# Two-layer graph attention kernel: rearranged dense-tile schedule, prefetch of the residual input, later output store, and the low half of the second softmax moved to GpSimd

A Trainium2 kernel in raw Bass, reviewed for correctness before it was run.

## The reference

~~~python
import numpy as np
import jax
import jax.numpy as jnp
def _softmax(x, axis=-1):
    return jax.nn.softmax(x, axis=axis)
def _gelu(x):
    return jax.nn.gelu(x, approximate=True)
def _silu(x):
    return jax.nn.silu(x)
def _sigmoid(x):
    return jax.nn.sigmoid(x)
def _layernorm(x, axis=-1, eps=1e-05):
    m = jnp.mean(x, axis=axis, keepdims=True)
    v = jnp.var(x, axis=axis, keepdims=True)
    return (x - m) / jnp.sqrt(v + eps)
def _scatter_add(tgt, idx, src, axis=0):
    return tgt.at[idx].add(src)
def _segment_sum(src, seg, n):
    return jax.ops.segment_sum(src, seg, n)
kernel_name = 'mk_adj_preln_d2_adj_r2_e89660'
def setup_inputs(seed: int=0):
    np.random.seed(seed)
    _w = jnp.asarray
    def _rec_inputs():
        import jax
        import jax.numpy as jnp
        _gk = jax.random.key(seed)
        x = 7.22e-05 + 1 * jax.random.normal(jax.random.fold_in(_gk, 1), (32, 256, 512), jnp.float32)
        _w = (1.0 + jnp.arange(256, dtype=jnp.float32)) ** (-0.5)
        _w = _w / _w.mean()
        _pij = jnp.clip(0.015625 * _w[:, None] * _w[None, :], 0.0, 1.0)
        _a = jax.random.uniform(jax.random.fold_in(_gk, 2), (32, 256, 256)) < _pij
        _a = jnp.logical_or(_a, jnp.eye(256, dtype=bool))
        adj = _a.astype(jnp.int32)
        return (x, adj)
    x, adj = _rec_inputs()
    def _L0_gnn_setup():
        import jax, jax.numpy as jnp
        import numpy as np
        import math
        D_MODEL = 512
        N_HEADS = 16
        D_HEAD = D_MODEL // N_HEADS
        B, S = (4, 1024)
        key = jax.random.key(seed)
        ks = jax.random.split(key, 10)
        x = jax.random.normal(ks[0], (B, S, D_MODEL), dtype=jnp.float32)
        mask = jax.random.randint(ks[1], (B, S, S), 0, 2, dtype=jnp.int32)
        eye = jnp.eye(S, dtype=jnp.int32)[None]
        mask = jnp.maximum(mask, eye)
        std = 1.0 / math.sqrt(D_MODEL)
        Wq = jax.random.normal(ks[2], (D_MODEL, D_MODEL), dtype=jnp.float32) * std
        Wk = jax.random.normal(ks[3], (D_MODEL, D_MODEL), dtype=jnp.float32) * std
        Wv = jax.random.normal(ks[4], (D_MODEL, D_MODEL), dtype=jnp.float32) * std
        Wo = jax.random.normal(ks[5], (D_MODEL, D_MODEL), dtype=jnp.float32) * std
        bq = jnp.zeros((D_MODEL,), dtype=jnp.float32)
        bk = jnp.zeros((D_MODEL,), dtype=jnp.float32)
        bv = jnp.zeros((D_MODEL,), dtype=jnp.float32)
        bo = jnp.zeros((D_MODEL,), dtype=jnp.float32)
        return {'x': x, 'mask': mask, 'Wq': Wq, 'bq': bq, 'Wk': Wk, 'bk': bk, 'Wv': Wv, 'bv': bv, 'Wo': Wo, 'bo': bo}
    _L0_gnn_all = _L0_gnn_setup()
    _L0_gnn_in = {k: v for k, v in _L0_gnn_all.items() if k in ('Wq', 'bq', 'Wk', 'bk', 'Wv', 'bv', 'Wo', 'bo')}
    del _L0_gnn_all
    def _L1_gnn_setup():
        import jax, jax.numpy as jnp
        import numpy as np
        IN_DIM = 512
        OUT_DIM = 512
        BATCH = 128
        NUM_OBJS = 100
        key = jax.random.key(seed)
        k1, k2, k3, k4, k5 = jax.random.split(key, 5)
        stdv = 1.0 / np.sqrt(OUT_DIM)
        feature = jax.random.normal(k1, (BATCH, NUM_OBJS, IN_DIM), dtype=jnp.float32)
        graph = jax.random.randint(k2, (BATCH, NUM_OBJS, NUM_OBJS), 0, 2, dtype=jnp.int32)
        weight = jax.random.uniform(k3, (IN_DIM, OUT_DIM), dtype=jnp.float32, minval=-stdv, maxval=stdv)
        wq = jax.random.uniform(k4, (IN_DIM, OUT_DIM), dtype=jnp.float32, minval=-stdv, maxval=stdv)
        wk = jax.random.uniform(k5, (IN_DIM, OUT_DIM), dtype=jnp.float32, minval=-stdv, maxval=stdv)
        return {'feature': feature, 'graph': graph, 'weight': weight, 'wq': wq, 'wk': wk}
    _L1_gnn_all = _L1_gnn_setup()
    _L1_gnn_in = {k: v for k, v in _L1_gnn_all.items() if k in ('weight', 'wq', 'wk')}
    del _L1_gnn_all
    return {'x': x, 'adj': adj, 'L0_gnn_Wq': _L0_gnn_in['Wq'], 'L0_gnn_bq': _L0_gnn_in['bq'], 'L0_gnn_Wk': _L0_gnn_in['Wk'], 'L0_gnn_bk': _L0_gnn_in['bk'], 'L0_gnn_Wv': _L0_gnn_in['Wv'], 'L0_gnn_bv': _L0_gnn_in['bv'], 'L0_gnn_Wo': _L0_gnn_in['Wo'], 'L0_gnn_bo': _L0_gnn_in['bo'], 'L1_gnn_weight': _L1_gnn_in['weight'], 'L1_gnn_wq': _L1_gnn_in['wq'], 'L1_gnn_wk': _L1_gnn_in['wk']}
def reference(x, adj, L0_gnn_Wq, L0_gnn_bq, L0_gnn_Wk, L0_gnn_bk, L0_gnn_Wv, L0_gnn_bv, L0_gnn_Wo, L0_gnn_bo, L1_gnn_weight, L1_gnn_wq, L1_gnn_wk):
    import jax
    import jax.numpy as jnp
    def _L0_gnn_ref(x, mask, Wq, bq, Wk, bk, Wv, bv, Wo, bo):
        import jax, jax.numpy as jnp
        import numpy as np
        import math
        D_MODEL = 512
        N_HEADS = 16
        D_HEAD = D_MODEL // N_HEADS
        B, S = (4, 1024)
        b, s, _ = x.shape
        scale = 1.0 / math.sqrt(D_HEAD)
        def heads(t):
            return t.reshape(b, s, N_HEADS, D_HEAD).transpose(0, 2, 1, 3)
        q = heads(x @ Wq + bq)
        k = heads(x @ Wk + bk)
        v = heads(x @ Wv + bv)
        scores = jnp.einsum('bhqd,bhkd->bhqk', q, k) * scale
        scores = jnp.where(mask[:, None] == 0, -jnp.inf, scores)
        attn = jax.nn.softmax(scores, axis=-1)
        out = jnp.einsum('bhqk,bhkd->bhqd', attn, v)
        out = out.transpose(0, 2, 1, 3).reshape(b, s, D_MODEL)
        return out @ Wo + bo
    def _L1_gnn_ref(feature, graph, weight, wq, wk):
        import jax, jax.numpy as jnp
        import numpy as np
        IN_DIM = 512
        OUT_DIM = 512
        BATCH = 128
        NUM_OBJS = 100
        output = jnp.einsum('bni,io->bno', feature, weight)
        q = jnp.einsum('bni,io->bno', feature, wq)
        k = jnp.einsum('bni,io->bno', feature, wk)
        alpha = jnp.einsum('bno,bmo->bnm', q, k)
        alpha = jnp.maximum(alpha, 0.0) * (graph != 0).astype(alpha.dtype)
        alpha = jax.nn.softmax(alpha, axis=1)
        return jnp.einsum('bnm,bmo->bno', alpha, output)
    h = jnp.maximum(_layernorm(x, axis=-1), 0.0)
    x = x + _L0_gnn_ref(h, adj, L0_gnn_Wq, L0_gnn_bq, L0_gnn_Wk, L0_gnn_bk, L0_gnn_Wv, L0_gnn_bv, L0_gnn_Wo, L0_gnn_bo)
    h = jnp.maximum(_layernorm(x, axis=-1), 0.0)
    x = x + _L1_gnn_ref(h, adj, L1_gnn_weight, L1_gnn_wq, L1_gnn_wk)
    return x
_drawn_inputs = setup_inputs
def setup_inputs(seed=0):
    import zlib
    import numpy as np
    out = dict(_drawn_inputs(seed))
    spreads = {'L0_gnn_bq': (0.0, 0.641),
     'L0_gnn_bk': (0.0, 0.8),
     'L0_gnn_bv': (0.0, 0.1),
     'L0_gnn_bo': (0.0, 0.1)}
    factors = {}
    for name, (base, spread) in spreads.items():
        noise = np.random.default_rng([zlib.crc32(name.encode()), seed]).standard_normal(out[name].shape)
        drawn = base * np.exp(spread * noise) if base else spread * noise
        out[name] = jnp.asarray(drawn.astype(out[name].dtype))
    for name, factor in factors.items():
        out[name] = (out[name] * factor).astype(out[name].dtype)
    return out
~~~

## The kernel before

This version passed the check below.

Parts that the change does not touch are left out, as marked.

~~~python
import concourse.bass as bass
from concourse import mybir
from contextlib import ExitStack
BATCH, NODES, DIM, HEADS = 32, 256, 512, 16
HEAD = DIM // HEADS
P = 128
KT = DIM // P
QT = NODES // P
GROUP = P // HEAD
VCOLS = 2 * HEAD + 1
VPITCH = VCOLS + 1
SCALE = HEAD ** -0.5
EPS = 1e-5
FAR = 3.0e38
RSQRT_SEED = 0x5F3759DF
NEWTON_ROUNDS = 3
TOP_EXPONENT = 5
BIAS_ROOM = 2.0 ** -8
E_LIFT = 2.0 ** 13
NSTEPS = (4 + 4 * NEWTON_ROUNDS, 2 + 3 * NEWTON_ROUNDS)
DENSE = [
    ["qk2a"],
    ["ot1", "qk2b"],
    ["wo0a", "wo0b"],
    ["wo1"],
    ["qk3"],
    ["v1", "h2_0", "h2_1"],
    ["h1_0", "h1_1", "g0"],
    ["g1"],
    ["hw0"],
    ["qk0"],
    ["al"],
    ["v0a"],
    ["hw1"],
    ["v0b", "av0"],
    ["av1", "qk1a"],
    ["ot0", "qk1b"],
]
RING = 3
AHEAD = 2
def tile(name):
    return name.rstrip("ab")
def step_of(name):
    return next(s for s, names in enumerate(DENSE) if name in names or name + "b" in names)
ORDER = [name for step in DENSE for name in step if not name.endswith("b")]
assert len(ORDER) % RING == 0 and len(DENSE) == HEADS
BANK = {tile(name): i % RING for i, name in enumerate(ORDER)}
ROLE = {"v1": 0, "ot1": -1, "qk2": 0, "wo0": -1, "wo1": -1, "qk3": 0, "h2_0": -1, "h2_1": -1,
        "hw0": -1, "g0": -1, "g1": -1, "h1_0": 1, "h1_1": 1, "hw1": -1, "qk0": 1, "al": -1,
        "av0": -1, "av1": -1, "qk1": 1, "ot0": 0, "v0": 1}
for name in ORDER:
    if name.endswith("a"):
        first = next(s for s, names in enumerate(DENSE) if name in names)
        ROLE[name] = ROLE[tile(name)] + (first > step_of(tile(name)))
        ROLE[tile(name) + "b"] = ROLE[tile(name)]
AL_STEP = step_of("al")
FULL_STEP = step_of("v1")
STATS1, VAR1, NORM1 = (8, 9), 9, 12
VAR2, NORM2 = 4, 5
X1_STEP, KEEP_STEP, FAR_STEP = 1, 3, 10
FINAL = (14, 15)
SPARE = [tile(name) for name in ORDER if tile(name) in ("hw0", "hw1", "g0", "g1", "al", "av0")]
LOADS = ("wq", "wk", "wv", "wk1_t", "wq1_t", "wo", "w1")
FIRST, EARLY = 4, 6
SPLIT_ORDER = ("wq", "wk", "wv", "wo", "w1", "wm")
TOP_STEP = 5
LAST_SCALE_STEP = step_of(SPARE[-1])
assert LAST_SCALE_STEP == 13 and len(SPARE) == KT + 2 and TOP_STEP + 4 < LAST_SCALE_STEP
def count(graph, per_graph, k):
    return graph * per_graph + (k + 1)
def started(graph):
    return not (isinstance(graph, int) and graph < 0)
def bank_before(name, t):
    at, shift = ORDER.index(name), 0
    while True:
        at -= RING
        if at < 0:
            at, shift = at + len(ORDER), shift - 1
        other = ORDER[at]
        graph = t + shift + ROLE[other]
        if t + shift == 0 and tile(other) in SPARE:
            return other, -1 - t
        if t + shift < -1:
# ... lines 84 to 86 left out
def two_layers(nc, x, adj, adj_t, wq, wk, wv, wo, bq, bk, bv, bo, w1, wq1_t, wk1_t, out):
    f32 = mybir.dt.float32
    bf16, f16, i32 = mybir.dt.bfloat16, mybir.dt.float16, mybir.dt.int32
    ALU, ACT, AX = mybir.AluOpType, mybir.ActivationFunctionType, mybir.AxisListType
# ... lines 91 to 95 left out
    with ctx:
        def sb(name, shape, dt):
            return ctx.enter_context(nc.sbuf_tensor(name, shape, dt))
        def bank(name):
            return ctx.enter_context(nc.psum_tensor(name, [P, 512], f32))
        def sem(name):
            return ctx.enter_context(nc.semaphore(name))
        WH = {n: sb(f"{n}_hi", [P, KT, DIM], f16) for n in SPLIT_ORDER}
        WL = {n: sb(f"{n}_lo", [P, KT, DIM], f16) for n in SPLIT_ORDER}
# ... lines 105 to 117 left out
        undo_out = sb("undo_out", [P, 1], f32)
        undo_final = sb("undo_final", [P, 1], f32)
        bias_q = sb("bias_q", [P, KT], f32)
        bias_k = sb("bias_k", [P, KT], f32)
        bias_v = sb("bias_v", [P, KT], f32)
        out_bias = sb("out_bias", [P, DIM], f32)
        xa = sb("xa", [P, QT, DIM], f32)
        x1 = sb("x1", [P, QT, DIM], f32)
        xo = sb("xo", [P, QT, DIM], f32)
        adj_in = sb("adj_in", [P, QT, NODES], i32)
        adjt_in = sb("adjt_in", [P, QT, NODES], i32)
        far_next = sb("far_next", [P, QT, NODES], bf16)
        far = sb("far", [P, QT, NODES], bf16)
        keep = sb("keep", [P, QT, NODES], bf16)
        h1H = sb("h1_hi", [P, KT, NODES], f16)
        h1L = sb("h1_lo", [P, KT, NODES], f16)
        stage = sb("stage", [P, 2, 4, NODES], f16)
        stack = sb("stack", [P, 2, GROUP, 2, NODES], f16)
        val = sb("val", [P, QT, HEADS, VPITCH], f16)
# ... lines 137 to 175 left out
        merged, merged_out = sem("merged"), sem("merged_out")
        top_ok, top_back = sem("top_ok"), sem("top_back")
        spread_ok, scale_back = sem("spread_ok"), sem("scale_back")
        scaled, scale_step = sem("scaled"), sem("scale_step")
        mm = {n: sem(f"mm_{n}") for n in
              ("h1", "qk", "v", "score", "turn", "pv", "ot", "wo", "h2", "g", "al", "hw", "av")}
        hi = {n: sem(f"hi_{n}") for n in ("h1", "qk", "v", "p", "ot", "h2", "g", "e", "hw")}
        exped, l1_exped = sem("exped"), sem("l1_exped")
        lo = {n: sem(f"lo_{n}") for n in ("h1", "qk", "v", "p", "ot", "h2", "g", "e", "hw")}
        masked, summed = sem("masked"), sem("summed")
        added, l1_masked, l1_maxed, l1_rcped, final = (
            sem("added"), sem("l1_masked"), sem("l1_maxed"), sem("l1_rcped"), sem("final"))
        stat = [sem("stat1"), sem("stat2")]
        var_ok = [sem("var_ok1"), sem("var_ok2")]
        normed = [sem("normed1"), sem("normed2")]
        far_ok, weighed = sem("far_ok"), sem("weighed")
        head_ok = sem("head_ok")
        l1_topped, l1_summed = sem("l1_topped"), sem("l1_summed")
        nstep = [sem("nstep1"), sem("nstep2")]
        dve_settled, pool_settled = sem("dve_settled"), sem("pool_settled")
        x1_ok, keep_ok, far_next_ok = sem("x1_ok"), sem("keep_ok"), sem("far_next_ok")
        RELEASE = {"v1": (lo["v"], 2, 1), "v0": (lo["v"], 2, 0),
                   "ot0": (lo["ot"], 2, 0), "ot1": (lo["ot"], 2, 1),
                   "wo0": (added, 2, 0), "wo1": (added, 2, 1),
                   "h1_0": (lo["h1"], 2, 0), "h1_1": (lo["h1"], 2, 1),
                   "h2_0": (lo["h2"], 2, 0), "h2_1": (lo["h2"], 2, 1),
                   "g0": (lo["g"], 2, 0), "g1": (lo["g"], 2, 1), "al": (l1_masked, 1, 0),
                   "hw0": (lo["hw"], 2, 0), "hw1": (lo["hw"], 2, 1),
                   "av0": (weighed, 2, 0), "av1": (weighed, 2, 1),
                   "qk0": (lo["qk"], 4, 0), "qk1": (lo["qk"], 4, 1),
                   "qk2": (lo["qk"], 4, 2), "qk3": (lo["qk"], 4, 3)}
        SOURCE = {"wq": wq, "wk": wk, "wv": wv, "wo": wo, "w1": w1, "wk1_t": wk1_t, "wq1_t": wq1_t}
# ... lines 208 to 219 left out
        block = ctx.enter_context(nc.Block())
        def settle(engine, settled):
            engine.sem_inc(settled, 1)
        def sweep(engine, body):
# ... lines 224 to 232 left out
        def _(sp):
            sp.dma_start(xa[:], x_v[0, :, :, :]).then_inc(xa_in, 16)
            sp.dma_start(bias_q[:], bq).then_inc(small_in, 16)
            sp.dma_start(bias_k[:], bk).then_inc(small_in, 16)
            sp.dma_start(bias_v[:], bv).then_inc(small_in, 16)
            sp.dma_start(out_bias[:], bo.broadcast_to([P, DIM])).then_inc(small_in, 16)
            for name in LOADS[:EARLY // 2]:
                for half in range(2):
                    load_raw(sp, name, half)
            def stack_heads(g, b):
                par = g % 2
                sp.wait_ge(lo["qk"], count(b, 4, g))
                for i in range(GROUP):
                    for j in range(4):
# ... lines 247 to 251 left out
            def body(t, prev, cur, nxt, later):
                p, n = t - 1, t + 1
                if nxt:
                    if started(t):
                        sp.wait_ge(far_next_ok, count(t, 1, 0))
                    sp.dma_start(adj_in[:], adj_v[n, :, :, :]).then_inc(adj_got, 16)
                if prev:
                    if started(p - 1):
                        sp.wait_ge(keep_ok, count(p - 1, 1, 0))
                    sp.dma_start(adjt_in[:], adjt_v[p, :, :, :]).then_inc(adjt_got, 16)
                if cur:
                    stack_heads(1, t)
                    stack_heads(2, t)
                    stack_heads(3, t)
                if nxt:
                    stack_heads(0, n)
                if nxt and not cur:
                    for name in LOADS[EARLY // 2:]:
                        for half in range(2):
                            load_raw(sp, name, half)
                if prev:
                    sp.wait_ge(final, count(p, 2, 1))
                    sp.dma_start(out_v[p, :, :, :], xo[:]).then_inc(stored, 16)
            sweep(sp, body)
            sp.wait_ge(stored, 16 * BATCH)
        @block.tensor
        def _(pe):
            def product(dst, parts, tiles, halves=(0, 1)):
                last = None
                for k in range(halves[0] * tiles // 2, (halves[-1] + 1) * tiles // 2):
                    (aH, bH), (aL, bL) = parts(k)
                    steps = ((aH, bH), (aH, bL), (aL, bH))
                    for s, (a, b) in enumerate(steps):
                        last = nc.tensor.matmul(dst, a, b, start=(k == 0 and s == 0),
# ... lines 286 to 362 left out
            WEIGHTS_BY = {("qk0", 0): (w_low, 4), ("v0", 0): (w_low, 6), ("wo0", 0): (w_low, 8),
                          ("hw0", 0): (w_low, 10), ("g0", 0): (w_low, 12)}
            def dense(name, t, step_t):
# ... lines 366 to 372 left out
                if other is not None and isinstance(t, int) and t + off < 0:
                    pe.wait_ge(merged_out, SPARE.index(tile(other)) + 1)
                elif other is not None:
                    s, per, idx = RELEASE[tile(other)]
# ... lines 377 to 413 left out
                elif name.startswith("ot"):
                    pe.wait_ge(head_ok, count(b, HEADS // 2, 4 * k + 3))
                    for c in range(2):
                        for q in range(QT):
# ... lines 418 to 448 left out
                else:
                    pe.wait_ge(lo["e"], count(b, 1, 0))
                    pe.wait_ge(lo["hw"], count(b, 2, 1))
                    product(dst[:], lambda m: ((eH[:, m, tok], hwH[:, m, :]),
                                               (eL[:, m, tok], hwL[:, m, :])), QT
                            ).then_inc(mm["av"], 1)
            def body(t, prev, cur, nxt, later):
                present = {-1: prev, 0: cur, 1: nxt}
                for s in range(HEADS):
# ... lines 458 to 479 left out
        def _(act):
# ... lines 481 to 492 left out
            def turned_high(u, b):
# ... lines 494 to 498 left out
                nc.scalar.activation(pH[:, u % 2, :, :],
                                     turned[u % 2][:].rearrange("p (k n) -> p k n", k=QT),
                                     ACT.Copy).then_inc(hi["p"], 1)
            def dense_high(name, b):
                k = int(name[-1]) if name != "al" else 0
                src = ring[BANK[name]]
                tok = slice(k * P, (k + 1) * P)
                if name.startswith("h1"):
# ... lines 507 to 510 left out
                    nc.scalar.activation(h1H[:, :, tok],
                                         src[:].rearrange("p (d n) -> p d n", d=KT),
                                         ACT.Relu).then_inc(hi["h1"], 1)
                elif name.startswith("h2"):
                    act.wait_ge(mm["h2"], count(b, 2, k))
                    if started(b - 1):
                        act.wait_ge(mm["al"], count(b - 1, 1, 0))
                    nc.scalar.activation(h2H[:, :, tok],
                                         src[:].rearrange("p (d n) -> p d n", d=KT),
                                         ACT.Relu).then_inc(hi["h2"], 1)
                elif name.startswith("qk"):
                    act.wait_ge(mm["qk"], count(b, 4, k))
# ... lines 523 to 526 left out
                    nc.scalar.activation(stage[:, k % 2, 2, :], src[:, NODES:2 * NODES],
                                         ACT.Identity, bias=bias_k[:, k:k + 1]
                                         ).then_inc(hi["qk"], 1)
                elif name.startswith("v"):
                    act.wait_ge(mm["v"], count(b, 2, k))
                    if started(b - 1):
                        act.wait_ge(mm["pv"], count(b - 1, HEADS, 8 * k + 7))
                    nc.scalar.activation(val[:, :, 8 * k:8 * k + 8, HEAD:2 * HEAD],
                                         src[:].rearrange("p (q h d) -> p q h d", q=QT, d=HEAD),
                                         ACT.Copy).then_inc(hi["v"], 1)
                elif name.startswith("ot"):
                    act.wait_ge(mm["ot"], count(b, 2, k))
                    if started(b - 1):
                        act.wait_ge(mm["wo"], count(b - 1, 2, 1))
                    nc.scalar.activation(oH[:, 2 * k:2 * k + 2, :],
                                         src[:].rearrange("p (c n) -> p c n", c=2),
                                         ACT.Copy).then_inc(hi["ot"], 1)
                elif name.startswith("hw"):
                    act.wait_ge(mm["hw"], count(b, 2, k))
                    if started(b - 1):
                        act.wait_ge(mm["av"], count(b - 1, 2, 1))
                    nc.scalar.activation(hwH[:, k, :], src[:], ACT.Copy).then_inc(hi["hw"], 1)
                elif name.startswith("g"):
                    act.wait_ge(mm["g"], count(b, 2, k))
                    if started(b - 1):
                        act.wait_ge(mm["al"], count(b - 1, 1, 0))
                    nc.scalar.activation(gH[:, 2 * k:2 * k + 2, :],
                                         src[:].rearrange("p (c n) -> p c n", c=2),
                                         ACT.Copy).then_inc(hi["g"], 1)
                elif name.startswith("av"):
                    act.wait_ge(mm["av"], count(b, 2, k))
                    if k == 0 and started(b - 1):
                        act.wait_ge(stored, count(b - 1, 16, 15))
                    nc.scalar.activation(xo[:, k, :], src[:], ACT.Copy, scale=undo_final[:, 0:1]
                                         ).then_inc(weighed, 1)
            def second_softmax(s, b):
                if s == AL_STEP + 1:
                    act.wait_ge(l1_topped, count(b, 1, 0))
                    for m in range(QT):
                        last = nc.scalar.activation(work[:, 1, m * NODES:(m + 1) * NODES],
                                                    work[:, 0, m * NODES:(m + 1) * NODES], ACT.Exp,
                                                    bias=l1_max[:, m:m + 1], scale=undo[:, 5:6],
                                                    accum_out=l1_sum[:, m:m + 1])
                    last.then_inc(l1_exped, 1)
                if s == AL_STEP + 2:
                    act.wait_ge(l1_rcped, count(b, 1, 0))
                    if started(b - 1):
                        act.wait_ge(mm["av"], count(b - 1, 2, 1))
                    for m in range(QT):
                        last = nc.scalar.activation(eH[:, m, :], work[:, 1, m * NODES:(m + 1) * NODES],
                                                    ACT.Copy, scale=l1_rcp[:, m:m + 1])
                    last.then_inc(hi["e"], 1)
            def body(t, prev, cur, nxt, later):
                p, n = t - 1, t + 1
                present = {-1: prev, 0: cur, 1: nxt}
                if prev:
                    if started(p - 1):
                        act.wait_ge(final, count(p - 1, 2, 1))
                    act.dma_start(x1[:], x_v[p, :, :, :]).then_inc(x1_in, 16)
                for s in range(HEADS):
                    if cur:
                        turned_high(s, t)
                    if cur and s + 1 < HEADS:
                        exponentials(s + 1, t)
                    elif nxt and s + 1 == HEADS:
                        exponentials(0, t + 1)
                    if prev:
                        second_softmax(s, p)
                    for name in DENSE[s]:
                        if present[ROLE[name]] and not name.endswith("a"):
                            dense_high(tile(name), t + ROLE[name])
                    if nxt and not cur and s == step_of("h1_1"):
                        act.wait_ge(scaled, 2)
                        for c in range(FIRST, EARLY):
                            split_high(c)
                    if cur and not prev and s == LAST_SCALE_STEP:
                        act.wait_ge(scaled, 3)
                    if cur and not prev and s >= LAST_SCALE_STEP:
                        at = EARLY + 2 * (s - LAST_SCALE_STEP)
                        for c in range(at, at + 2):
                            split_high(c)
                    if "h1_1" in DENSE[s] and later:
                        act.wait_ge(mm["h1"], count(n, 2, 1))
                        act.dma_start(xa[:], x_v[n + 1, :, :, :]).then_inc(xa_in, 16)
            sweep(act, body)
        @block.vector
        def _(dve):
            steps = [0]
            def step(ins):
# ... lines 616 to 644 left out
            def split_low(c):
                _, low, src, by = split_parts(c)
                dve.wait_ge(w_high, c + 1)
                nc.vector.scalar_tensor_tensor(out=low, in0=src, scalar=by,
                                               in1=split_parts(c)[0], op0=ALU.mult,
                                               op1=ALU.subtract).then_inc(w_low, 1)
            def merged_low(at):
                src = ring[BANK[SPARE[at]]][:]
# ... lines 653 to 685 left out
            def turned_low(u, b):
                dve.wait_ge(hi["p"], count(b, HEADS, u))
                nc.vector.tensor_tensor(pL[:, u % 2, :, :],
                                        turned[u % 2][:].rearrange("p (k n) -> p k n", k=QT),
                                        pH[:, u % 2, :, :], ALU.subtract).then_inc(lo["p"], 1)
            def sum_parts(pair, b):
                dve.wait_ge(mm["pv"], count(b, HEADS, 2 * pair + 1))
                if pair >= 2:
                    dve.wait_ge(head_ok, count(b, HEADS // 2, pair - 2))
                elif started(b - 1):
                    dve.wait_ge(head_ok, count(b - 1, HEADS // 2, HEADS // 2 + pair - 2))
                nc.vector.reciprocal(o_rcp[:, pair % 2, :], pv4[:, :, 2 * HEAD])
                parts = pv4[:, :, 0:2 * HEAD].rearrange("p g (b d) -> p g d b", d=HEAD)
# ... lines 699 to 738 left out
            def relu_low(dst, src, high, done):
                nc.vector.scalar_tensor_tensor(out=dst, in0=src, scalar=0.0,
                                               in1=high, op0=ALU.max,
                                               op1=ALU.subtract).then_inc(done, 1)
            def dense_low(name, b):
                k = int(name[-1]) if name != "al" else 0
                src = ring[BANK[name]]
                tok = slice(k * P, (k + 1) * P)
                if name.startswith("h1"):
                    dve.wait_ge(hi["h1"], count(b, 2, k))
                    relu_low(h1L[:, :, tok], src[:].rearrange("p (d n) -> p d n", d=KT),
                             h1H[:, :, tok], lo["h1"])
                elif name.startswith("h2"):
                    dve.wait_ge(hi["h2"], count(b, 2, k))
                    relu_low(h2L[:, :, tok], src[:].rearrange("p (d n) -> p d n", d=KT),
                             h2H[:, :, tok], lo["h2"])
                elif name.startswith("qk"):
                    dve.wait_ge(hi["qk"], count(b, 4, k))
                    nc.vector.scalar_tensor_tensor(
                        out=stage[:, k % 2, 1, :], in0=src[:, 0:NODES], scalar=bias_q[:, k:k + 1],
                        in1=stage[:, k % 2, 0, :], op0=ALU.add, op1=ALU.subtract)
                    nc.vector.scalar_tensor_tensor(
                        out=stage[:, k % 2, 3, :], in0=src[:, NODES:2 * NODES],
                        scalar=bias_k[:, k:k + 1], in1=stage[:, k % 2, 2, :],
                        op0=ALU.add, op1=ALU.subtract).then_inc(lo["qk"], 1)
                elif name.startswith("v"):
                    dve.wait_ge(hi["v"], count(b, 2, k))
                    nc.vector.tensor_tensor(
                        val[:, :, 8 * k:8 * k + 8, 0:HEAD],
# ... lines 768 to 770 left out
                elif name.startswith("ot"):
                    dve.wait_ge(hi["ot"], count(b, 2, k))
                    nc.vector.tensor_tensor(oL[:, 2 * k:2 * k + 2, :],
                                            src[:].rearrange("p (c n) -> p c n", c=2),
                                            oH[:, 2 * k:2 * k + 2, :], ALU.subtract
                                            ).then_inc(lo["ot"], 1)
                elif name.startswith("wo"):
                    dve.wait_ge(mm["wo"], count(b, 2, k))
                    if k == 0:
                        dve.wait_ge(x1_ok, count(b, 1, 0))
                    nc.vector.scalar_tensor_tensor(out=x1[:, k, :], in0=src[:],
                                                   scalar=undo_out[:, 0:1], in1=x1[:, k, :],
                                                   op0=ALU.mult, op1=ALU.add).then_inc(added, 1)
                    dve.wait_ge(added, count(b, 2, k))
                    tile_stats(1, x1, k)
                elif name.startswith("hw"):
                    dve.wait_ge(hi["hw"], count(b, 2, k))
                    nc.vector.tensor_tensor(hwL[:, k, :], src[:], hwH[:, k, :],
                                            ALU.subtract).then_inc(lo["hw"], 1)
                elif name.startswith("g"):
                    dve.wait_ge(hi["g"], count(b, 2, k))
                    nc.vector.tensor_tensor(gL[:, 2 * k:2 * k + 2, :],
                                            src[:].rearrange("p (c n) -> p c n", c=2),
                                            gH[:, 2 * k:2 * k + 2, :], ALU.subtract
                                            ).then_inc(lo["g"], 1)
                elif name == "al":
                    dve.wait_ge(mm["al"], count(b, 1, 0))
                    dve.wait_ge(keep_ok, count(b, 1, 0))
                    nc.vector.scalar_tensor_tensor(
                        out=work[:, 0, :].rearrange("p (m n) -> p m n", m=QT),
                        in0=src[:].rearrange("p (m n) -> p m n", m=QT), scalar=0.0, in1=keep[:],
                        op0=ALU.max, op1=ALU.mult).then_inc(l1_masked, 1)
            def second_softmax(s, b):
                if s == AL_STEP + 1:
                    dve.wait_ge(l1_masked, count(b, 1, 0))
                    nc.vector.tensor_reduce(l1_max[:], work[:, 0, :].rearrange(
                        "p (m n) -> p m n", m=QT), AX.X, ALU.max, negate=True).then_inc(l1_maxed, 1)
                    dve.wait_ge(l1_maxed, count(b, 1, 0))
                    nc.vector.tensor_scalar(l1_max[:], l1_max[:], undo[:, 5:6], None, ALU.mult
                                            ).then_inc(l1_topped, 1)
                if s == AL_STEP + 2:
                    dve.wait_ge(l1_exped, count(b, 1, 0))
                    nc.vector.tensor_scalar(l1_sum[:], l1_sum[:], 1.0 / E_LIFT, None, ALU.mult
                                            ).then_inc(l1_summed, 1)
                    dve.wait_ge(l1_summed, count(b, 1, 0))
                    nc.vector.reciprocal(l1_rcp[:], l1_sum[:]).then_inc(l1_rcped, 1)
                if s == AL_STEP + 3:
                    dve.wait_ge(hi["e"], count(b, 1, 0))
                    for m in range(QT):
                        last = nc.vector.scalar_tensor_tensor(
                            out=eL[:, m, :], in0=work[:, 1, m * NODES:(m + 1) * NODES],
                            scalar=l1_rcp[:, m:m + 1], in1=eH[:, m, :],
                            op0=ALU.mult, op1=ALU.subtract)
                    last.then_inc(lo["e"], 1)
            def body(t, prev, cur, nxt, later):
                p, n = t - 1, t + 1
                present = {-1: prev, 0: cur, 1: nxt}
                for s in range(HEADS):
                    if prev and s == NORM2:
                        second_normalise(p)
                    if prev:
                        second_softmax(s, p)
                    if s == 0 and prev:
                        sum_parts(HEADS // 2 - 1, p)
                    if cur:
                        turned_low(s, t)
                    if s == FULL_STEP and cur:
                        dense_low("v1", t)
                    if s > 0 and s % 2 == 0 and cur:
                        sum_parts(s // 2 - 1, t)
                    if cur and s + AHEAD < HEADS:
                        mask(s + AHEAD, t)
                    elif nxt and s + AHEAD >= HEADS:
                        if s + AHEAD == HEADS:
                            dve.wait_ge(far_next_ok, count(n, 1, 0))
                            if cur:
                                dve.wait_ge(masked, count(t, HEADS, HEADS - 1))
                            nc.vector.tensor_copy(far[:], far_next[:]).then_inc(far_ok, 1)
                        mask(s + AHEAD - HEADS, n)
                    if s == VAR2 and prev:
                        aggregate(1, p)
                        reciprocal_deviation(p)
                    if s in STATS1 and later:
                        first_stats(STATS1.index(s), n + 1)
                    for name in DENSE[s]:
                        if name == "v1" and cur:
                            continue
                        if present[ROLE[name]] and not name.endswith("a"):
                            dense_low(tile(name), t + ROLE[name])
                        elif cur and not prev and tile(name) in SPARE and not name.endswith("a"):
                            merged_low(SPARE.index(tile(name)))
                    if nxt and not cur and s == step_of("h1_1"):
                        for half in range(2):
                            raw_top("wv", half, 0)
                        find_scale(1, 2, 1, pv)
                        nc.vector.sem_inc(scaled, 1)
                        for c in range(FIRST, EARLY):
                            split_low(c)
                    if cur and not prev and TOP_STEP <= s < TOP_STEP + 4:
                        at = s - TOP_STEP
                        raw_top(("wo", "w1")[at // 2], at % 2, at // 2)
                    if cur and not prev and s >= LAST_SCALE_STEP:
                        at = EARLY + 2 * (s - LAST_SCALE_STEP)
                        for c in range(at, at + 2):
                            split_low(c)
            for q in range(QT):
                first_stats(q, 0)
            step(nc.vector.memset(tops[:], 0.0))
            step(nc.vector.memset(top[:], 0.0))
            dve.wait_ge(small_in, 64)
            nc.vector.tensor_copy(bv_wide[:], bias_v[:].unsqueeze(2).broadcast_to([P, KT, P])
                                  ).then_inc(ones_ok, 1)
            nc.vector.memset(val[:, :, :, 2 * HEAD:VPITCH], 1.0).then_inc(ones_ok, 1)
            nc.vector.memset(ones[:], 1.0).then_inc(ones_ok, 1)
            for at, bias in enumerate((bias_q, bias_k)):
                step(nc.vector.tensor_reduce(most[:, at:at + 1], bias[:], AX.X, ALU.max,
                                             apply_absolute_value=True))
                step(nc.vector.tensor_scalar(tops[:, at, 2:3], most[:, at:at + 1], BIAS_ROOM, None,
                                             ALU.mult))
            for at, name in enumerate(("wq", "wk")):
# ... lines 891 to 904 left out
        def _(pool):
            nc.gpsimd.memset(ident[:], 0.0).then_inc(ident_ok, 1)
            pool.wait_ge(ident_ok, 1)
            nc.gpsimd.affine_select(out=ident[:], in_=ident[:], compare_op=ALU.not_equal, fill=1.0,
                                    base=0, pattern=[[-1, P]], channel_multiplier=1
                                    ).then_inc(ident_ok, 1)
            def reciprocal_deviation(b):
# ... lines 912 to 914 left out
                def step(ins):
                    ins.then_inc(nstep[0], 1)
                    pool.wait_ge(nstep[0], count(b, NSTEPS[0], at[0]))
                    settle(pool, pool_settled)
                    at[0] += 1
                pool.wait_ge(var_ok[0], count(b, 1, 0))
                settle(pool, pool_settled)
                step(nc.gpsimd.tensor_scalar(minus_mean[:], meanvar[0][:, :, 0], -1.0, None,
                                             ALU.mult))
                step(nc.gpsimd.tensor_scalar(v, meanvar[0][:, :, 1], EPS, None, ALU.add))
                step(nc.gpsimd.tensor_scalar(a, v.bitcast(i32), -0.5, float(RSQRT_SEED),
                                             ALU.mult, ALU.add))
                step(nc.gpsimd.tensor_copy(y.bitcast(i32), a))
                for _ in range(NEWTON_ROUNDS):
                    step(nc.gpsimd.tensor_tensor(a, y, y, ALU.mult))
                    step(nc.gpsimd.tensor_tensor(c, a, v, ALU.mult))
                    step(nc.gpsimd.tensor_scalar(a, c, -0.5, 1.5, ALU.mult, ALU.add))
                    step(nc.gpsimd.tensor_tensor(y, y, a, ALU.mult))
            def first_normalise(b):
                pool.wait_ge(nstep[0], count(b, NSTEPS[0], NSTEPS[0] - 1))
                settle(pool, pool_settled)
                for q in range(QT):
                    nc.gpsimd.tensor_scalar(xa[:, q, :], xa[:, q, :], minus_mean[:, q:q + 1],
                                            rstd[0][:, q:q + 1], ALU.add, ALU.mult
                                            ).then_inc(normed[0], 1)
            def residual(k, b):
                pool.wait_ge(weighed, count(b, 2, k))
                nc.gpsimd.tensor_tensor(xo[:, k, :], xo[:, k, :], x1[:, k, :], ALU.add
                                        ).then_inc(final, 1)
            def norm_heads(pair, b):
                pool.wait_ge(summed, count(b, HEADS // 2, pair))
                if started(b - 1):
                    pool.wait_ge(mm["ot"], count(b - 1, 2, pair // 4))
                for q in range(QT):
                    at = 2 * pair * HEAD
                    dst = heads_out[:, q, at:at + 2 * HEAD].rearrange("p (h d) -> p h d", h=2)
                    last = nc.gpsimd.tensor_tensor(
                        dst, o_sum[:, pair % 2, q:q + 3:2, :],
                        o_rcp[:, pair % 2, q:q + 3:2].unsqueeze(2).broadcast_to([P, 2, HEAD]),
                        ALU.mult)
                last.then_inc(head_ok, 1)
            def body(t, prev, cur, nxt, later):
                p, n = t - 1, t + 1
                for s in range(HEADS):
                    if s == VAR1 and later:
                        reciprocal_deviation(n + 1)
                    if s == 0 and prev:
                        norm_heads(HEADS // 2 - 1, p)
                    elif s > 0 and s % 2 == 0 and cur:
                        norm_heads(s // 2 - 1, t)
                    if s == NORM1 and later:
                        first_normalise(n + 1)
                    for k in range(QT):
                        if s == FINAL[k] and prev:
                            residual(k, p)
                    if s == X1_STEP and prev and not started(p - 1):
                        pool.wait_ge(merged_out, KT + 1)
                    if s == X1_STEP and prev:
                        pool.wait_ge(x1_in, count(p, 16, 15))
                        for q in range(QT):
                            last = nc.gpsimd.tensor_tensor(x1[:, q, :], x1[:, q, :], out_bias[:],
                                                           ALU.add)
                        last.then_inc(x1_ok, 1)
                    if s == KEEP_STEP and prev:
                        pool.wait_ge(adjt_got, count(p, 16, 15))
                        if started(p - 1):
                            pool.wait_ge(l1_masked, count(p - 1, 1, 0))
                        settle(pool, pool_settled)
                        for q in range(QT):
                            last = nc.gpsimd.tensor_scalar(keep[:, q, :], adjt_in[:, q, :], 0, 0,
                                                           ALU.is_equal, ALU.is_equal)
                        last.then_inc(keep_ok, 1)
                    if s == FAR_STEP and nxt:
                        pool.wait_ge(adj_got, count(n, 16, 15))
                        if started(t):
                            pool.wait_ge(far_ok, count(t, 1, 0))
                        settle(pool, pool_settled)
                        for q in range(QT):
# ... lines 993 to 998 left out
def kernel(**inputs):
# ... lines 1000 to 1018 left out
    args = {n: nc.dram_tensor(f"{n}_dram", a.shape, mybir.dt.from_np(a.dtype),
                              kind="ExternalInput").ap() for n, a in arrays.items()}
    out = nc.dram_tensor("out_dram", (BATCH, NODES, DIM), mybir.dt.float32,
# ... lines 1022 to 1026 left out
~~~

## The change

The change rebalances the sixteen-step software pipeline. Dense tiles move between steps so that each engine's load is more even; `v1` becomes a split tile (`v1a`, `v1b`), and `qk1` and `v0` become whole tiles. The residual input is prefetched into a new buffer `xin` one trip ahead, and the output store moves into the following trip so that it delays nothing. The low half of the second softmax's weights, `eL`, moves from the Vector engine to GpSimd to relieve the Vector engine.

~~~diff
--- before.py
+++ after.py
@@ -22,20 +22,20 @@
     ["qk2a"],
     ["ot1", "qk2b"],
     ["wo0a", "wo0b"],
     ["wo1"],
+    ["v1a"],
     ["qk3"],
-    ["v1", "h2_0", "h2_1"],
-    ["h1_0", "h1_1", "g0"],
+    ["h2_0", "h2_1", "v1b"],
+    ["g0", "h1_0", "h1_1"],
     ["g1"],
-    ["hw0"],
     ["qk0"],
     ["al"],
-    ["v0a"],
+    ["hw0"],
     ["hw1"],
-    ["v0b", "av0"],
-    ["av1", "qk1a"],
-    ["ot0", "qk1b"],
+    ["qk1"],
+    ["av0", "av1"],
+    ["ot0", "v0"],
 ]
 RING = 3
 AHEAD = 2
 def tile(name):
@@ -53,20 +53,19 @@
         first = next(s for s, names in enumerate(DENSE) if name in names)
         ROLE[name] = ROLE[tile(name)] + (first > step_of(tile(name)))
         ROLE[tile(name) + "b"] = ROLE[tile(name)]
 AL_STEP = step_of("al")
-FULL_STEP = step_of("v1")
-STATS1, VAR1, NORM1 = (8, 9), 9, 12
+STATS1, VAR1, NORM1 = (9, 10), 10, 13
 VAR2, NORM2 = 4, 5
-X1_STEP, KEEP_STEP, FAR_STEP = 1, 3, 10
-FINAL = (14, 15)
+X1_STEP, XIN_STEP, KEEP_STEP, FAR_STEP = 1, 4, 3, 11
+FINAL = (15, 15)
 SPARE = [tile(name) for name in ORDER if tile(name) in ("hw0", "hw1", "g0", "g1", "al", "av0")]
 LOADS = ("wq", "wk", "wv", "wk1_t", "wq1_t", "wo", "w1")
 FIRST, EARLY = 4, 6
 SPLIT_ORDER = ("wq", "wk", "wv", "wo", "w1", "wm")
 TOP_STEP = 5
 LAST_SCALE_STEP = step_of(SPARE[-1])
-assert LAST_SCALE_STEP == 13 and len(SPARE) == KT + 2 and TOP_STEP + 4 < LAST_SCALE_STEP
+assert LAST_SCALE_STEP == 14 and len(SPARE) == KT + 2 and TOP_STEP + 4 < LAST_SCALE_STEP
 def count(graph, per_graph, k):
     return graph * per_graph + (k + 1)
 def started(graph):
     return not (isinstance(graph, int) and graph < 0)
@@ -123,8 +122,9 @@
         out_bias = sb("out_bias", [P, DIM], f32)
         xa = sb("xa", [P, QT, DIM], f32)
         x1 = sb("x1", [P, QT, DIM], f32)
         xo = sb("xo", [P, QT, DIM], f32)
+        xin = sb("xin", [P, QT, DIM], f32)
         adj_in = sb("adj_in", [P, QT, NODES], i32)
         adjt_in = sb("adjt_in", [P, QT, NODES], i32)
         far_next = sb("far_next", [P, QT, NODES], bf16)
         far = sb("far", [P, QT, NODES], bf16)
@@ -188,9 +188,9 @@
         stat = [sem("stat1"), sem("stat2")]
         var_ok = [sem("var_ok1"), sem("var_ok2")]
         normed = [sem("normed1"), sem("normed2")]
         far_ok, weighed = sem("far_ok"), sem("weighed")
-        head_ok = sem("head_ok")
+        head_ok, e_ok = sem("head_ok"), sem("e_ok")
         l1_topped, l1_summed = sem("l1_topped"), sem("l1_summed")
         nstep = [sem("nstep1"), sem("nstep2")]
         dve_settled, pool_settled = sem("dve_settled"), sem("pool_settled")
         x1_ok, keep_ok, far_next_ok = sem("x1_ok"), sem("keep_ok"), sem("far_next_ok")
@@ -260,20 +260,24 @@
                         sp.wait_ge(keep_ok, count(p - 1, 1, 0))
                     sp.dma_start(adjt_in[:], adjt_v[p, :, :, :]).then_inc(adjt_got, 16)
                 if cur:
                     stack_heads(1, t)
+                if prev and started(p - 1):
+                    store(p - 1)
+                if cur:
                     stack_heads(2, t)
                     stack_heads(3, t)
                 if nxt:
                     stack_heads(0, n)
                 if nxt and not cur:
                     for name in LOADS[EARLY // 2:]:
                         for half in range(2):
                             load_raw(sp, name, half)
-                if prev:
-                    sp.wait_ge(final, count(p, 2, 1))
-                    sp.dma_start(out_v[p, :, :, :], xo[:]).then_inc(stored, 16)
+            def store(b):
+                sp.wait_ge(final, count(b, 2, 1))
+                sp.dma_start(out_v[b, :, :, :], xo[:]).then_inc(stored, 16)
             sweep(sp, body)
+            store(BATCH - 1)
             sp.wait_ge(stored, 16 * BATCH)
         @block.tensor
         def _(pe):
             def product(dst, parts, tiles, halves=(0, 1)):
@@ -578,13 +582,13 @@
                     last.then_inc(hi["e"], 1)
             def body(t, prev, cur, nxt, later):
                 p, n = t - 1, t + 1
                 present = {-1: prev, 0: cur, 1: nxt}
-                if prev:
-                    if started(p - 1):
-                        act.wait_ge(final, count(p - 1, 2, 1))
-                    act.dma_start(x1[:], x_v[p, :, :, :]).then_inc(x1_in, 16)
                 for s in range(HEADS):
+                    if cur and s == XIN_STEP:
+                        if prev:
+                            act.wait_ge(x1_ok, count(p, 1, 0))
+                        act.dma_start(xin[:], x_v[t, :, :, :]).then_inc(x1_in, 16)
                     if cur:
                         turned_high(s, t)
                     if cur and s + 1 < HEADS:
                         exponentials(s + 1, t)
@@ -601,10 +605,10 @@
                             split_high(c)
                     if cur and not prev and s == LAST_SCALE_STEP:
                         act.wait_ge(scaled, 3)
                     if cur and not prev and s >= LAST_SCALE_STEP:
-                        at = EARLY + 2 * (s - LAST_SCALE_STEP)
-                        for c in range(at, at + 2):
+                        at = EARLY + 3 * (s - LAST_SCALE_STEP)
+                        for c in range(at, at + 3):
                             split_high(c)
                     if "h1_1" in DENSE[s] and later:
                         act.wait_ge(mm["h1"], count(n, 2, 1))
                         act.dma_start(xa[:], x_v[n + 1, :, :, :]).then_inc(xa_in, 16)
@@ -813,16 +817,8 @@
                     nc.vector.tensor_scalar(l1_sum[:], l1_sum[:], 1.0 / E_LIFT, None, ALU.mult
                                             ).then_inc(l1_summed, 1)
                     dve.wait_ge(l1_summed, count(b, 1, 0))
                     nc.vector.reciprocal(l1_rcp[:], l1_sum[:]).then_inc(l1_rcped, 1)
-                if s == AL_STEP + 3:
-                    dve.wait_ge(hi["e"], count(b, 1, 0))
-                    for m in range(QT):
-                        last = nc.vector.scalar_tensor_tensor(
-                            out=eL[:, m, :], in0=work[:, 1, m * NODES:(m + 1) * NODES],
-                            scalar=l1_rcp[:, m:m + 1], in1=eH[:, m, :],
-                            op0=ALU.mult, op1=ALU.subtract)
-                    last.then_inc(lo["e"], 1)
             def body(t, prev, cur, nxt, later):
                 p, n = t - 1, t + 1
                 present = {-1: prev, 0: cur, 1: nxt}
                 for s in range(HEADS):
@@ -833,10 +829,8 @@
                     if s == 0 and prev:
                         sum_parts(HEADS // 2 - 1, p)
                     if cur:
                         turned_low(s, t)
-                    if s == FULL_STEP and cur:
-                        dense_low("v1", t)
                     if s > 0 and s % 2 == 0 and cur:
                         sum_parts(s // 2 - 1, t)
                     if cur and s + AHEAD < HEADS:
                         mask(s + AHEAD, t)
@@ -852,10 +846,8 @@
                         reciprocal_deviation(p)
                     if s in STATS1 and later:
                         first_stats(STATS1.index(s), n + 1)
                     for name in DENSE[s]:
-                        if name == "v1" and cur:
-                            continue
                         if present[ROLE[name]] and not name.endswith("a"):
                             dense_low(tile(name), t + ROLE[name])
                         elif cur and not prev and tile(name) in SPARE and not name.endswith("a"):
                             merged_low(SPARE.index(tile(name)))
@@ -869,10 +861,10 @@
                     if cur and not prev and TOP_STEP <= s < TOP_STEP + 4:
                         at = s - TOP_STEP
                         raw_top(("wo", "w1")[at // 2], at % 2, at // 2)
                     if cur and not prev and s >= LAST_SCALE_STEP:
-                        at = EARLY + 2 * (s - LAST_SCALE_STEP)
-                        for c in range(at, at + 2):
+                        at = EARLY + 3 * (s - LAST_SCALE_STEP)
+                        for c in range(at, at + 3):
                             split_low(c)
             for q in range(QT):
                 first_stats(q, 0)
             step(nc.vector.memset(tops[:], 0.0))
@@ -936,8 +928,20 @@
                 for q in range(QT):
                     nc.gpsimd.tensor_scalar(xa[:, q, :], xa[:, q, :], minus_mean[:, q:q + 1],
                                             rstd[0][:, q:q + 1], ALU.add, ALU.mult
                                             ).then_inc(normed[0], 1)
+            def second_softmax(b):
+                pool.wait_ge(hi["e"], count(b, 1, 0))
+                settle(pool, pool_settled)
+                for m in range(QT):
+                    part = work[:, 1, m * NODES:(m + 1) * NODES]
+                    last = nc.gpsimd.tensor_scalar(part, part, l1_rcp[:, m:m + 1], None, ALU.mult)
+                last.then_inc(e_ok, 1)
+                pool.wait_ge(e_ok, count(b, 1, 0))
+                settle(pool, pool_settled)
+                nc.gpsimd.tensor_tensor(eL[:].rearrange("p m n -> p (m n)"), work[:, 1, :],
+                                        eH[:].rearrange("p m n -> p (m n)"), ALU.subtract
+                                        ).then_inc(lo["e"], 1)
             def residual(k, b):
                 pool.wait_ge(weighed, count(b, 2, k))
                 nc.gpsimd.tensor_tensor(xo[:, k, :], xo[:, k, :], x1[:, k, :], ALU.add
                                         ).then_inc(final, 1)
@@ -961,8 +965,10 @@
                     if s == 0 and prev:
                         norm_heads(HEADS // 2 - 1, p)
                     elif s > 0 and s % 2 == 0 and cur:
                         norm_heads(s // 2 - 1, t)
+                    if s == AL_STEP + 3 and prev:
+                        second_softmax(p)
                     if s == NORM1 and later:
                         first_normalise(n + 1)
                     for k in range(QT):
                         if s == FINAL[k] and prev:
@@ -971,9 +977,9 @@
                         pool.wait_ge(merged_out, KT + 1)
                     if s == X1_STEP and prev:
                         pool.wait_ge(x1_in, count(p, 16, 15))
                         for q in range(QT):
-                            last = nc.gpsimd.tensor_tensor(x1[:, q, :], x1[:, q, :], out_bias[:],
+                            last = nc.gpsimd.tensor_tensor(x1[:, q, :], xin[:, q, :], out_bias[:],
                                                            ALU.add)
                         last.then_inc(x1_ok, 1)
                     if s == KEEP_STEP and prev:
                         pool.wait_ge(adjt_got, count(p, 16, 15))
~~~

## The check

The check is the build for the chip, then a run in the instruction-level simulator with its race detector on. The run must end, and the outputs must be finite and agree with the reference within bounds. The ways it can end:

A. it passes
B. a data race: two accesses to the same memory (SBUF, PSUM or DRAM) that nothing orders, a PSUM bank conflict among them
C. a semaphore race: a wait that different increments can meet, or an increment or clear that is not ordered with a wait and can change what the wait sees
D. deadlock or hang: instructions wait on each other for ever, whether the build finds the cycle, the simulator stops, or the run times out
E. NaN or inf turns up in an output or on the way
F. wrong values: finite, but they differ from the reference by more than the check allows
G. a read of memory that was never written or still holds another tile's data, or an access out of bounds
H. the build refuses the kernel: no space, an operand or instruction that the hardware rules do not allow, or a check of the builder such as low-precision accumulation
I. the chip stops the program with an error

## The review, before the run

**Ring banks (riskiest).** Three PSUM banks are dealt out by `BANK = {tile(name): i % RING for i, name in enumerate(ORDER)}`, and `ORDER` drops names ending in "b". The new `ORDER` is qk2a 0, ot1 1, wo0a 2, wo1 3, v1a 4, qk3 5, h2_0 6, h2_1 7, g0 8, h1_0 9, h1_1 10, g1 11, qk0 12, al 13, hw0 14, hw1 15, qk1 16, av0 17, av1 18, ot0 19, v0 20. That is 21 names, so the assert on `RING` holds.

`v1` has index 4 and bank 1. `h2_1` has index 7, also bank 1, and its predecessor in `bank_before` is `v1a`. `v1` is opened at step 4 and closed only by `v1b`, which is last in `["h2_0", "h2_1", "v1b"]`. Four tiles (v1, qk3, h2_0, h2_1) are therefore started before the first one finishes, in three banks.

Working through trip 1, the first with both `prev` and `cur`, at step 6:
- PE takes `h2_0` in bank 0 after `added` shows wo1 evacuated.
- PE reaches `h2_1` and must wait for `RELEASE["v1"]`, which is `(lo["v"], 2, 1)`. For graph 1 that is `lo["v"] >= 4`.
- The increment to 4 comes from the Vector engine's `dense_low("v1")`. It needs `hi["v"] >= 4` from ScalarE, which needs `mm["v"] >= 4` from `v1b`.
- In list order, `v1b` sits behind the blocked `h2_1` on PE.

The PE loop body is not shown, so suppose PE issued `v1b` first. ScalarE still runs `for name in DENSE[s]` in list order. Its `h2_1` does `act.wait_ge(mm["h2"], count(b, 2, k))` before it reaches `v1`. So `mm["h2"]` waits on `lo["v"]`, that on `hi["v"]`, and that on ScalarE, which waits on `mm["h2"]`. The cycle closes either way.

The old schedule was safe. `v0a` (index 15) was closed by `v0b` before `av1` (index 18) wanted its bank, and `v1` was whole and listed before `h2_0`. The other remaining splits are safe: only `ot1` lies between `qk2a` and `qk2b`, and nothing lies between `wo0a` and `wo0b`.

Trips -1 and 0 do not hit the cycle, because `h2` has role -1 and is absent there.

**xin and x1.** The load of graph t waits for `x1_ok` of p, so GpSimd has read the old contents. GpSimd waits `x1_in >= 16p+16`. There are 32 loads and 32 reads. GpSimd's write of `x1` follows its own `residual`, whose wait on `weighed` covers the Vector readers transitively. Safe.

**xo and store.** `store(p - 1)` waits for both `final` increments. `av0` of the next graph waits on `stored`. The last two graphs are stored in trip 32 and after the sweep, giving 16·32 in all. `not started(p - 1)` in the GpSimd body implies that trip 1 is peeled, so no index -1 arises in the store. Safe.

**work, l1_rcp and eL on GpSimd.** The in-place scale waits on `hi["e"]`, so ScalarE has finished reading. The subtract waits on `e_ok`. The next write of `work` follows `mm["av"]` on ScalarE, or `x1_ok` on the Vector engine. `av` waits on `lo["e"]`. Safe.

**First-trip weight work.** `SPARE` is g0, g1, al, hw0, hw1, av0, so `LAST_SCALE_STEP` is 14 and the assert passes. Steps 14 and 15 with three chunks each cover 6 to 11, so `w_low` reaches 12 as `WEIGHTS_BY` expects. Safe.

**Counts for v and qk.** v0 at step 15 precedes the next trip's v1, and the qk order is still 0, 1, 2, 3. Safe.

**Space and numerics.** `xin` adds 4 KiB per partition, and a rough sum of the visible buffers leaves room. Scaling and then subtracting gives the same `eL` as the fused form, up to rounding.

The place that deserves the least trust is step 6, where `h2_1` needs the bank of the unfinished `v1`.

Chances: A 4%, B 3%, C 1%, D 89%, E 0.5%, F 1%, G 0.5%, H 1%, I 0%.

Forecast: D

## The result

The version deadlocked.

~~~text
DeadlockException: Deadlock detected!
simulate(): machine quiescent with 9 timeline(s) still parked — deadlock:
  core 0 I-1362: parked on SemWait { wait: SyncWait { sync_type: semaphore, id: 166, ant_name: Some("lo_v"), wait_mode: sem_ge_imm, wait_value: Some(4), wait_reg: None }, receive_overhead_ns: 12 }
  core 0 I-214: parked on SemWait { wait: SyncWait { sync_type: semaphore, id: 165, ant_name: Some("lo_qk"), wait_mode: sem_ge_imm, wait_value: Some(9), wait_reg: None }, receive_overhead_ns: 0 }
  core 0 I-4176: parked on SemWait { wait: SyncWait { sync_type: semaphore, id: 148, ant_name: Some("mm_h2"), wait_mode: sem_ge_imm, wait_value: Some(2), wait_reg: None }, receive_overhead_ns: 8 }
  core 0 I-4178: parked on DeviceAcquire { device: Engine { engine: Activation, component: WAIT_STAGE }, role: OTHER, parts: DeviceParts { mask: 65535, mode: 0 } }
  core 0 I-5392: parked on SemWait { wait: SyncWait { sync_type: semaphore, id: 158, ant_name: Some("hi_h2"), wait_mode: sem_ge_imm, wait_value: Some(2), wait_reg: None }, receive_overhead_ns: 7 }
  core 0 I-5394: parked on DeviceAcquire { device: Engine { engine: DVE, component: WAIT_STAGE }, role: OTHER, parts: DeviceParts { mask: 65535, mode: 0 } }
  core 0 I-5396: parked on DeviceAcquire { device: Engine { engine: DVE, component: WAIT_STAGE }, role: OTHER, parts: DeviceParts { mask: 65535, mode: 0 } }
  core 0 I-5399: parked on DeviceAcquire { device: Engine { engine: DVE, component: WAIT_STAGE }, role: OTHER, parts: DeviceParts { mask: 65535, mode: 0 } }
  core 0 I-6643: parked on SemWait { wait: SyncWait { sync_type: semaphore, id: 174, ant_name: Some("summed"), wait_mode: sem_ge_imm, wait_value: Some(12), wait_reg: None }, receive_overhead_ns: 8 }
  Core 0: ACT waits for PE, PE waits for DVE, DVE waits for ACT.
  The program has branches, so an instruction said to be still to come may never run.
  Core 0: ACT is stuck at I-4176 (Activation, kernel.py:522): mm_h2 (Sem148) is 1 and must be >= 2. PE I-1366 (Matmult, kernel.py:397) would add 1, but comes 4 instructions after I-1362, where PE is stuck; 8 more instructions would add to it.
  Core 0: PE is stuck at I-1362 (EventSemaphore, just before kernel.py:397): lo_v (Sem166) is 3 and must be >= 4. DVE I-5394 (TensorTensor, kernel.py:770) would add 1, but comes 1 instruction after I-5392, where DVE is stuck; 6 more instructions would add to it.
  Core 0: DVE is stuck at I-5392 (TensorScalarPtr, kernel.py:744): hi_h2 (Sem158) is 1 and must be >= 2. ACT I-4176 (Activation, kernel.py:522) would add 1, but ACT is stuck at it; 8 more instructions would add to it.
[cut]
~~~

## The repair

A later version passed the same check. Against the failing version:

~~~diff
--- before.py
+++ after.py
@@ -17,20 +17,20 @@
 TOP_EXPONENT = 5
 BIAS_ROOM = 2.0 ** -8
 E_LIFT = 2.0 ** 13
 NSTEPS = (4 + 4 * NEWTON_ROUNDS, 2 + 3 * NEWTON_ROUNDS)
 DENSE = [
     ["qk2a"],
     ["ot1", "qk2b"],
     ["wo0a", "wo0b"],
     ["wo1"],
+    ["qk3"],
     ["v1a"],
-    ["qk3"],
     ["h2_0", "h2_1", "v1b"],
     ["g0", "h1_0", "h1_1"],
     ["g1"],
     ["qk0"],
     ["al"],
     ["hw0"],
     ["hw1"],
     ["qk1"],
     ["av0", "av1"],
@@ -970,18 +970,20 @@
                         second_softmax(p)
                     if s == NORM1 and later:
                         first_normalise(n + 1)
                     for k in range(QT):
                         if s == FINAL[k] and prev:
                             residual(k, p)
                     if s == X1_STEP and prev and not started(p - 1):
                         pool.wait_ge(merged_out, KT + 1)
                     if s == X1_STEP and prev:
+                        if started(p - 1):
+                            pool.wait_ge(final, count(p - 1, 2, 1))
                         pool.wait_ge(x1_in, count(p, 16, 15))
                         for q in range(QT):
                             last = nc.gpsimd.tensor_tensor(x1[:, q, :], xin[:, q, :], out_bias[:],
                                                            ALU.add)
                         last.then_inc(x1_ok, 1)
                     if s == KEEP_STEP and prev:
                         pool.wait_ge(adjt_got, count(p, 16, 15))
                         if started(p - 1):
                             pool.wait_ge(l1_masked, count(p - 1, 1, 0))
~~~

## Which parts matter

Each of these was run through the same check:

- only the part of the repair at lines 26 to 27 (from `["v1a"],`) of the failing version: failed with a data race ("RaceCondition: Single-core race (core 0) / WRITE(x1) without proper synchronization with prior op READ(x1) which is Pool instruction #123, but this WRITE is only synchronized with Pool instructions through #118. / Prior Instruction I-6725 :  PL TensorTensor wait:S[weighed]>=1 out=[dt.float32@xo_set:[[1024, 128], [1, 512]]] in=[dt.float32@xo_set:[[1024, 128], [1, 512]], dt.float32@x1_set:[[1024, 128], [1, 512]]] op=AluOpType.add  update:S[final]++1")
- only the part of the repair at lines 979 to 979 (from `pool.wait_ge(x1_in, count(p, 16, 15))`) of the failing version: deadlocked, as before

## Why

The fault is the order of `["v1a"],`, `["qk3"],` and `["h2_0", "h2_1", "v1b"],` in `DENSE`, because `DENSE` also deals out the PSUM banks. `ORDER` skips names that end in "b", and `BANK` takes index modulo `RING` = 3. `v1a` has index 4, `qk3` 5, `h2_0` 6 and `h2_1` 7. So `h2_1` takes bank 1 directly after `v1`, but `v1` is not finished until `v1b`, which the same step lists after `h2_1`.

The tool's numbers fix the place.
- `mm_h2` must be 2: `count(0, 2, 1)`, so graph 0, tile `h2_1`. Its role is -1, so this is trip 1.
- `lo_v` must be 4: `count(1, 2, 1)`, from `RELEASE["v1"]`, so `v1` of graph 1. Its role is 0, again trip 1. The value 3 is `v0` and `v1` of graph 0 and `v0` of graph 1.

On each engine, in code order:
- ScalarE runs `dense_high` in list order: `h2_0`, `h2_1`, then `v1`. It stands at I-4176, the `h2_1` activation, and waits for `mm_h2`.
- PE's increment of `mm_h2` is I-1366, four instructions after I-1362. PE stands at I-1362, where it waits for `lo_v` >= 4 to take the bank.
- The Vector engine's increment of `lo_v` is I-5394, one instruction after I-5392. It stands at I-5392, the `h2_1` call of `relu_low`, and waits for `hi_h2` >= 2, which I-4176 would give.

That closes the ring. The cycle does not pass through `mm_v`, so where PE places `v1b` does not matter to it. The other engines only wait further on: `lo_qk` >= 9 is `stack_heads(0, 2)`, and `summed` >= 12 is `norm_heads(3, 1)`, both in trip 1.

Swapping `v1a` and `qk3` removes the deadlock. `qk3` becomes index 4 and `v1a` index 5, so `h2_1` now follows `qk3`, which is whole and listed two steps earlier. `v1` is followed in its bank by `g0`, in the step after `v1b`. That is a cure, because the circular need is gone. The run with only this part no longer deadlocked.

It failed instead with a second, independent fault: a race on `x1`. The prior read waits for `weighed` >= 1, which is `count(0, 2, 0)`: `residual(0, 0)`, at step 15 of trip 1. The next write of `x1` is GpSimd's `xin` plus `out_bias`, at step 1 of trip 2. The old code ordered the two: ScalarE waited for `final` of `p - 1` before its DMA into `x1`, and GpSimd then waited for `x1_in`. The change loads `xin` behind `x1_ok` alone, so only GpSimd's program order is left, and the detector does not count that as synchronization. The deadlock came first because it stops trip 1 at step 6.

The repair's `pool.wait_ge(final, count(p - 1, 2, 1))` puts the missing order back. It does nothing for the deadlock: alone, it deadlocked as before. Both parts together passed, so the repair needs both.

The other rearrangements stay in the passing version: the `eL` work on GpSimd, the later store, and three chunks per step. They have nothing to do with either failure. Parts of PE's `dense` and loop body are left out above, so its order is known only from the tool's report.

## On a chip

The deadlock would hang a chip too: three engines wait on semaphores that none of them can raise, which rests on the code and on the Trainium skill's "Debugging Trainium Hangs", where an unsatisfiable set of semaphore waits is a cause of hangs. For the hidden `x1` race no harm on a chip is shown: the skill's "GPSIMD Engine Reference" warns of a core reading partitions that a different core wrote, whereas here each core would read and then overwrite its own partitions.

## The review in hindsight

The forecast was right, and for the right cause. The deciding step was writing out `ORDER` with indices: "`h2_1` has index 7, also bank 1", with `v1a` as its predecessor, set against `v1b` being "last in `["h2_0", "h2_1", "v1b"]`". It also placed the stop in trip 1 at step 6 with `lo["v"] >= 4`, which the tool's numbers bear out. Because PE's body was left out, it tested the other order too and found "The cycle closes either way".

Its chain differs a little from the tool's. It ran from `lo_v` through `hi["v"]` to ScalarE. The Vector engine in fact stopped one instruction before `v1`, on `hi_h2`. Both chains are real.

There is one real flaw: "GpSimd's write of `x1` follows its own `residual`, whose wait on `weighed` covers the Vector readers transitively. Safe." That assumes program order on GpSimd orders the residual's read of `x1` against the next write. The detector does not count that order. The diff deletes `act.wait_ge(final, count(p - 1, 2, 1))`, and no wait on GpSimd between step 15 and step 1 of the next trip covers those `residual` calls. The run with only the swap reported exactly this race, behind the deadlock.

## What to carry to other kernels

When a schedule list also deals out a ring of banks, recompute each tile's predecessor after every reordering. Check that no split tile is still open when the tile one ring later is listed, on every engine that walks the list, because evacuating engines can close the cycle as well as the matmul engine. When a change moves a load to a new buffer, list every hazard the deleted wait was ordering, including reads and writes that now fall on one engine: a first failure can hide a second one.
